# A change to a kernel

A Trainium2 kernel in raw Bass for eight cores. Each change is traced through the code before it is run; then its result is given, and at the end why.

## The inputs

From the reference program:

~~~python
kernel_name = 'mk_sandwich_d1_jaxref_2048_fb4429'
def setup_inputs(seed: int = 0):
    np.random.seed(seed)
    _w = jnp.asarray
    def _L0_attn_setup():
        import jax, jax.numpy as jnp
        import numpy as np
        DIM = 2048
        HEADS = 32
        WINDOW = 8
        B = 4
        N = 197
        def _local_mask(w, n):
            i = jnp.arange(n)[:, None]
            j = jnp.arange(n)[None, :]
            d = jnp.abs(i - j).astype(jnp.float32)
            in_win = (j >= i - w) & (j < i + w)
            return jnp.where(in_win, (w - d / 2.0) / w, 0.0)
        key = jax.random.key(seed)
        k1, k2, k3, k4 = jax.random.split(key, 4)
        x = jax.random.normal(k1, (B, N, DIM), dtype=jnp.float32)
        qkv_w = jax.random.normal(k2, (3 * DIM, DIM), dtype=jnp.float32) * 0.02
        proj_w = jax.random.normal(k3, (DIM, DIM), dtype=jnp.float32) * 0.02
        proj_b = jax.random.normal(k4, (DIM,), dtype=jnp.float32) * 0.02
        return {'x': x, 'qkv_w': qkv_w, 'proj_w': proj_w, 'proj_b': proj_b}
    _L0_attn_in = _L0_attn_setup()
    def _L0_ffn_setup():
        import jax, jax.numpy as jnp
        import numpy as np
        D_IN = 2048
        D_OUT = 2048
        EPS = 1e-05
        key = jax.random.key(seed)
        k_x, k_w = jax.random.split(key)
        x = jax.random.normal(k_x, (8, 2048, D_IN), dtype=jnp.float32)
        weight = jax.random.normal(k_w, (D_OUT, D_IN), dtype=jnp.float32)
        gamma = jnp.ones((D_OUT,), dtype=jnp.float32)
        beta = jnp.zeros((D_OUT,), dtype=jnp.float32)
        ln_weight = jnp.ones((D_IN,), dtype=jnp.float32)
        ln_bias = jnp.zeros((D_IN,), dtype=jnp.float32)
        return {'x': x, 'weight': weight, 'gamma': gamma, 'beta': beta, 'ln_weight': ln_weight, 'ln_bias': ln_bias}
    _L0_ffn_in = _L0_ffn_setup()
    _d = {
        "L0_attn_x": _L0_attn_in["x"],
        "L0_attn_qkv_w": _L0_attn_in["qkv_w"],
        "L0_attn_proj_w": _L0_attn_in["proj_w"],
        "L0_attn_proj_b": _L0_attn_in["proj_b"],
        "L0_ffn_weight": _L0_ffn_in["weight"],
        "L0_ffn_gamma": _L0_ffn_in["gamma"],
        "L0_ffn_beta": _L0_ffn_in["beta"],
        "L0_ffn_ln_weight": _L0_ffn_in["ln_weight"],
        "L0_ffn_ln_bias": _L0_ffn_in["ln_bias"],
    }
    _x0 = _d["L0_attn_x"]
    _d["L0_attn_x"] = jax.random.normal(jax.random.fold_in(jax.random.key(seed), 1), (1, 8192, 2048), dtype=_x0.dtype)
    del _x0
    return _d
~~~

## The kernel

This version passes the check below. Parts that the changes do not touch are left out, as marked.

~~~python
import numpy as np
import ml_dtypes
import concourse.bass as bass
import concourse.mybir as mybir
from concourse.bass_utils import run_bass_kernel_spmd
F32 = mybir.dt.float32
BF16 = mybir.dt.bfloat16
FP8 = mybir.dt.float8e4
U8 = mybir.dt.uint8
AF = mybir.ActivationFunctionType
ALU = mybir.AluOpType
AX = mybir.AxisListType
D = 2048
HD = 64
NCORES = 8
OWN = 1024
HALO = 8
NT = 8
TOK = OWN + 2 * HALO
KWIN = 144
KG = 347
SW = NT * KWIN
PSTEP = 5 * 128
NEG = -1.0e30
EPS = 1e-5
SEQ = 8192
NB = 512
HALFW = 8 * NB
FULLW = 16 * NB
VROW = 8 * 128
V_ITEMS = ([(0, vt) for vt in range(8)] + [(0, 8)] + [(1, vt) for vt in range(8)]
           + [(2, vt) for vt in range(8)] + [(2, 8)] + [(3, vt) for vt in range(8)])
STEPS = 64
LAG_S = 3
LAG_T = LAG_S + 3
QUERIES = 2 * KWIN
ACT_APPLIES = (0, 5, 7)
LEAD = 1
FFN0 = 1 + NT - LEAD
SLOTS = FFN0 + NT
NBANK = 6
HS = 1024
ATT_STRIPS = 27
class Count:
    def __init__(self, nc, name):
        self.sem = nc.alloc_semaphore(name)
        self.n = 0
    def on(self, inst):
        self.n += 1
        inst.then_inc(self.sem, 1)
        return self.n
def build_program():
    nc = bass.Bass("TRN2", target_bir_lowering=False)
    x_hbm = nc.dram_tensor("x_shard", [OWN + 2 * HALO, D], F32, kind="ExternalInput").ap()
    qk_strips = nc.dram_tensor("qk_strips", [32, 128, 16, 128], F32, kind="ExternalInput").ap()
    v_w = nc.dram_tensor("v_w", [4, 128, FULLW], F32, kind="ExternalInput").ap()
    proj_wt = nc.dram_tensor("proj_wt", [4, 128, FULLW], F32, kind="ExternalInput").ap()
    ffn_wt = nc.dram_tensor("ffn_wt", [D, D], F32, kind="ExternalInput").ap()
    bias_bc = nc.dram_tensor("bias_bc", [3, 128, D], F32, kind="ExternalInput").ap()
    lnwb_bc = nc.dram_tensor("lnwb_bc", [2, 128, D], BF16, kind="ExternalInput").ap()
    masks = nc.dram_tensor("masks", [2, 128, SW], BF16, kind="ExternalInput").ap()
    ident_in = nc.dram_tensor("ident", [128, 128], BF16, kind="ExternalInput").ap()
    y_hbm = nc.dram_tensor("y_scratch", [OWN, D], F32, kind="Internal").ap()
    sc_scr = nc.dram_tensor("sc_scr", [1], F32, kind="Internal").ap()
    out_hbm = nc.dram_tensor("out", [OWN, D], F32, kind="ExternalOutput").ap()
    def sem(name):
        return nc.alloc_semaphore(name)
    base = (nc.sbuf_base + 63) // 64 * 64
    at_small = base
# ... lines 70 to 72 left out
    at_lnT = at_wp + 32768
    at_v = at_lnT + 32 * TOK
    at_f = at_v + 16 * VROW * 2
    size_f = 69760
    nc.alloc_sbuf_tensor("arena", [128, at_f + size_f - nc.sbuf_base], U8)
    def place(name, cols, dtype, at, rows=128):
        return nc.alloc_sbuf_tensor_at(name, [rows, cols], dtype, offset=at)
    ident = place("identb", 128, BF16, at_small)
    rolled = place("rolledb", 128, BF16, at_small + 256)
    tst = place("tst", NT * 16, F32, at_small + 512)
    amaxc = place("amaxc", 32, F32, at_small + 1024)
    bnst = place("bnst", 9 * 24, F32, at_small + 1152)
# ... lines 85 to 103 left out
    VTOK = place("VTOK", 16 * VROW, BF16, at_v)
# ... lines 105 to 109 left out
    pstrip = place("pstrip", 2 * PSTEP, BF16, at_f + 49280)
    vhal = place("vhal", NB, F32, at_f + 60032, rows=64)
    QT = place("QT", 2 * OWN, BF16, at_f + 51840)
    tstrip = place("tstrip", 12 * KWIN, F32, at_f + 55936)
    ptbuf = place("ptbuf", 8 * 128, BF16, at_f + 62848)
    ptail = place("ptail", 2 * 64, BF16, at_f + 64896)
    maskm = place("maskm", SW, BF16, at_f + 65152)
    maskb = place("maskb", SW, BF16, at_f + 67456)
    lnw = place("lnw", D, BF16, at_f + 8192)
    lnb = place("lnb", D, BF16, at_f + 12288)
    ymid = place("ymid", D, F32, at_f + 49152)
# ... lines 121 to 128 left out
    attnT3 = attnT[:].rearrange("p (k c) -> p k c", c=OWN)
# ... lines 130 to 132 left out
    banks = [nc.alloc_psum_tensor(f"bank{i}", [128, NB], F32) for i in range(8)]
    vbanks = banks[0:4]
    tpx = [banks[4][:].bitcast(BF16), banks[5][:].bitcast(BF16)]
    qkbanks = banks[0:3]
    sbanks = banks[3:5]
    tbank = banks[5][:].bitcast(BF16)
    obank = banks[6]
    mbanks = [banks[7], banks[2], banks[0], banks[1], banks[3], banks[4]]
    tpe = [banks[5][:].bitcast(BF16), banks[6][:].bitcast(BF16)]
    ident_in_sem = sem("ident_in")
    consts = sem("consts")
    var_ready = sem("x_var_ready")
    padded = sem("padded")
# ... lines 146 to 160 left out
    def xs(u):
        slot = (u - 1) % 5
        if u == 0:
            return xhalo[:]
        return xbuf[:, slot * D:(slot + 1) * D] if slot < 3 else (xbuf3 if slot == 3 else xbuf4)[:]
    def x_rows(u):
        return 2 * HALO if u == 0 else 128
    def x_applied(u):
        count = len([i for i in range(u + 1) if (i in ACT_APPLIES) == (u in ACT_APPLIES)])
        return (applied_s if u in ACT_APPLIES else applied_v), count
    def ls(u):
        return lnbf[:, u % 2 * D:(u % 2 + 1) * D]
    def mvc(u, i, n=1):
        return mv[:, 4 * u + i:4 * u + i + n]
    def x_evac(u, half):
        src = tpx[half].rearrange("p (k c) -> p k c", c=128)
        parts = [(0, 0, 8), (8, 8 + OWN, 8)] if u == 0 else [(0, 8 + 128 * (u - 1), 128)]
        return [(lnT3[:, half * 8:(half + 1) * 8, do:do + wd], src[:, :, so:so + wd]) for so, do, wd in parts]
    def v_evac(n):
        ng, vt = V_ITEMS[n]
        return (VTOK4[:, 4 * ng:4 * ng + 4, vt, :], vbanks[n % 4][:].rearrange("p (h c) -> p h c", c=128))
    def v_end(ng, b, h2):
        p0 = 32 * (2 * (b % 2) + h2)
        return Vt4[p0:p0 + 16, 4 * ng:4 * ng + 4, b // 2, 64 * h2:64 * h2 + 64]
    def v_by_dve(n):
        return V_ITEMS[n][1] == 8 or n % 2 == 0
    def v_evacuated(n):
        count = len([i for i in range(n + 1) if v_by_dve(i) == v_by_dve(n)])
        return (v_evv if v_by_dve(n) else v_evs), count
# ... lines 190 to 202 left out
    exped = sem("exped")
    recip = sem("recip")
    normed = sem("normed")
    p_tr = sem("p_transposed")
    p_ev = sem("p_evacuated")
    o_mm = sem("o_mm")
    o_evv = sem("o_evacuated_v")
    o_evs = sem("o_evacuated_s")
    fw_in = [sem("f_w_in0"), sem("f_w_in1")]
    signed = sem("f_signed")
    amaxed = sem("f_amaxed")
    def step(g):
        return 0 <= g < STEPS
    def wslot(n):
        return wbf[:, (n % 4) * D:(n % 4 + 1) * D]
    def qt(ph):
        return QT[:, (ph % 2) * OWN:(ph % 2 + 1) * OWN]
    def ktz(ph):
        return KTz[:, (ph % 2) * 2 * TOK:(ph % 2 + 1) * 2 * TOK].rearrange("p (h c) -> p h c", c=TOK)
    def ts(g):
        return tstrip[:, (g % 3) * 4 * KWIN:(g % 3 + 1) * 4 * KWIN]
    def ts3(g):
        return ts(g).rearrange("p (u c) -> p u c", c=KWIN)
    def pu(g):
        return pstrip[:, (g % 2) * PSTEP:(g % 2) * PSTEP + 512].rearrange("p (u c) -> p u c", c=128)
    def p_ends(g):
        return pstrip[:, (g % 2) * PSTEP + 512:(g % 2 + 1) * PSTEP]
    def pt(g):
        return ptbuf[:, (g % 2) * 512:(g % 2 + 1) * 512]
    def pt_end(g, i):
        return ptail[64 * i:64 * i + 64, (g % 2) * 64 + 32 * i:(g % 2) * 64 + 32 * i + 32].rearrange(
            "p (h c) -> p h c", c=16)
    def window(mask_, g, i):
        b = 2 * (g % 4) + i
        return mask_[:, b * KWIN:(b + 1) * KWIN][:, None, :].broadcast_to([128, 2, KWIN])
    def neg_max(g):
        return soft[:, (g % 4) * 12:(g % 4) * 12 + 4]
    def total(g):
        return soft[:, (g % 4) * 12 + 4:(g % 4) * 12 + 8]
    def rtotal(g):
        return soft[:, (g % 4) * 12 + 8:(g % 4) * 12 + 12]
    def done_groups(G, half):
        return [n for n in range(5 * STEPS // 4) if step(G) and (16 * n + 15) // 10 == 2 * G + half]
    def o_out(g, h2):
        ph, i = divmod(g, 4)
        return (attnT[h2 * 64:h2 * 64 + 64, ph * OWN + 256 * i:ph * OWN + 256 * i + 256]
                .rearrange("p (b c) -> p b c", c=128),
                obank[h2 * 64:h2 * 64 + 64, :].rearrange("p (b h c) -> p b h c", h=2, c=128)[:, :, h2, :])
    def fw_strip(i):
        return ffn_wt[(i // 2) * 128:(i // 2 + 1) * 128, (i % 2) * HS:(i % 2 + 1) * HS]
    def fw_slot(i):
        return fwstage[:, (i % 2) * HS:(i % 2 + 1) * HS]
    def fw_sign(i):
        return Wf[:, (i // 2) * 2 * VROW + (i % 2) * HS:(i // 2) * 2 * VROW + (i % 2 + 1) * HS]
    def att_strip(G):
        kc, odd = divmod(G - 11, 4)
        i = 2 * kc + odd // 2
        return i if kc >= 0 and odd % 2 == 0 and i < ATT_STRIPS else None
    lead = [("p", t_, ng) for t_, ng in ((0, 0), (0, 1), (1, 0), (1, 1), (2, 0), (2, 1), (0, 2), (0, 3))]
    rest = [("p", t_, ng) for t_ in range(LEAD, NT) for ng in range(4) if ("p", t_, ng) not in lead]
    ffn = [("f", t_, ng) for t_ in range(NT) for ng in range(4)]
    order = lead + rest + ffn
    gidx = {g: i for i, g in enumerate(order)}
    early = [(i, kc) for i in range(4) for kc in range(14)]
    wp_in = [sem(f"p_w_in{ng}") for ng in range(4)]
    projb_in = sem("projb_in")
    lnp_in = [sem("lnw_in"), sem("lnb_in")]
# ... lines 270 to 281 left out
    y_out = sem("t_y_out")
    y_sq = sem("t_y_sq")
    xn_made = sem("t_xn_made")
    half_tr = sem("t_half_transposed")
    tev_v = sem("t_tr_evac_v")
    tev_s = sem("t_tr_evac_s")
    col_max = sem("t_col_max")
    all_max = sem("t_all_max")
    max_out = sem("t_max_out")
    max_in = sem("t_max_in")
    y_in = [sem("t_y_in0"), sem("t_y_in1")]
# ... lines 293 to 302 left out
    out_made = sem("t_out_made")
# ... lines 304 to 306 left out
    def sc(t_, i, n=1):
        return tst[:, t_ * 16 + i:t_ * 16 + i + n]
    def at(t_):
        return abuf[:, (t_ % 3) * D:(t_ % 3 + 1) * D]
    def xb(t_):
        return xnb[:, (t_ % 2) * D:(t_ % 2 + 1) * D]
    def ft(t_):
        return fbuf[:, (t_ % 3) * D:(t_ % 3 + 1) * D]
    def yt(t_):
        return ybuf[:, (t_ % 2) * D:(t_ % 2 + 1) * D]
    def bank(i):
        return mbanks[i % NBANK][:]
    def halfT(t_, half):
        return (attnT3[:, half * 8:(half + 1) * 8, 128 * t_:128 * t_ + 128],
                tpe[half].rearrange("p (k c) -> p k c", c=128))
    def block(ap, ng):
        return ap[:, ng * NB:(ng + 1) * NB]
    def tail_strips(s):
        return range(ATT_STRIPS + 3 * (s - 1), min(32, ATT_STRIPS + 3 * s)) if s >= 1 else range(0)
    def job(j):
        return 0 <= j < NT
    def turned(s):
        return s - 3 if job(s - 3) else None
    with nc.Block() as blk:
        @blk.sync
        def _(q):
            q.dma_start(out=xhalo[0:8, :], in_=x_hbm[0:8, :]).then_inc(x_in[0], 16)
            q.dma_start(out=xhalo[8:16, :], in_=x_hbm[OWN + HALO:OWN + 2 * HALO, :]).then_inc(x_in[0], 16)
            q.dma_start(out=ident[:], in_=ident_in).then_inc(ident_in_sem, 16)
            q.wait_ge(*x_applied(7))
            q.wait_ge(*x_applied(8))
            q.dma_start(out=maskm[:], in_=masks[0]).then_inc(mask_in[0], 16)
            q.dma_start(out=maskb[:], in_=masks[1]).then_inc(mask_in[1], 16)
            q.dma_start(out=projb[:], in_=bias_bc[0]).then_inc(projb_in, 16)
            for i in range(32):
                if i >= 2:
                    q.wait_ge(signed, i - 1)
                    q.wait_ge(amaxed, i - 1)
                q.dma_start(out=fw_slot(i), in_=fw_strip(i)).then_inc(fw_in[i % 2], 16)
            q.wait_ge(all_max, 1)
            q.dma_start(out=sc_scr[None, :], in_=srow[:]).then_inc(max_out, 16)
            q.wait_ge(max_out, 16)
            q.dma_start(out=scalev[:], in_=sc_scr[None, :].to_broadcast((128, 1))).then_inc(max_in, 16)
            q.wait_ge(bank_mm, gidx[("p", NT - 1, 3)] + 1)
            q.dma_start(out=gam[:], in_=bias_bc[1]).then_inc(gb_in[0], 16)
            q.dma_start(out=bet[:], in_=bias_bc[2]).then_inc(gb_in[1], 16)
            for t_ in range(NT):
                q.wait_ge(y_out, 16 * (t_ + 1))
                if t_ >= 2:
                    q.wait_ge(out_made, t_ - 1)
                q.dma_start(out=yt(t_), in_=y_hbm[128 * t_:128 * t_ + 128, :]).then_inc(y_in[t_ % 2], 16)
            for ng in range(4):
                q.wait_ge(out_made, NT + ng)
                q.dma_start(out=block(out_hbm[OWN - 128:OWN, :], ng), in_=block(ft(NT - 1), ng)).then_inc(last_out, 16)
            q.wait_ge(last_out, 64)
        @blk.gpsimd
        def _(g_):
            def load_x(u):
                if u >= 6:
                    g_.wait_ge(*x_applied(u - 5))
                g_.dma_start(out=xs(u), in_=x_hbm[HALO + 128 * (u - 1):HALO + 128 * u, :]).then_inc(x_in[u], 16)
            def load_quarter(i):
                c0 = i * 4 * NB
                g_.dma_start(out=vwbf[:, c0:c0 + 4 * NB], in_=v_w[0][:, c0:c0 + 4 * NB]).then_inc(vq_in[i], 16)
            def load_v(ng):
                g_.dma_start(out=vwbf[:, (ng % 2) * FULLW:(ng % 2 + 1) * FULLW], in_=v_w[ng]
                             ).then_inc(vw_in[ng - 1], 16)
            def load_strip(n):
                if n >= 4:
                    g_.wait_ge(group_mm, 5 * (n // 2 - 1))
                g_.dma_start(out=wslot(n), in_=qk_strips[n // 2 + 16 * (n % 2)].rearrange("p k c -> p (k c)")
                             ).then_inc(qk_in[n % 4], 16)
            def load_proj(ng):
                g_.dma_start(out=Wp[:, ng * FULLW:(ng + 1) * FULLW], in_=proj_wt[ng]).then_inc(wp_in[ng], 16)
            def bias(g, i):
                g_.wait_ge(masked, 2 * g + i + 1)
                g_.tensor_add(ts3(g)[:, 2 * i:2 * i + 2, :], ts3(g)[:, 2 * i:2 * i + 2, :],
                              window(maskb, g, i)).then_inc(biased, 1)
# ... lines 385 to 420 left out
            for G in range(STEPS + LAG_T):
# ... lines 422 to 424 left out
                if G == STEPS:
                    g_.wait_ge(group_mm, 5 * STEPS // 4)
                    load_proj(2)
                    load_proj(3)
# ... lines 429 to 431 left out
                if step(r_):
                    g_.wait_ge(recip, r_ + 1)
                    if r_ >= 2:
                        g_.wait_ge(p_tr, r_ - 1)
                    g_.tensor_mul(p_ends(r_).rearrange("p (u c) -> p u c", c=32)[:, :, 0:16], ts3(r_)[:, :, 128:KWIN],
                                  rtotal(r_)[:, :, None].broadcast_to([128, 4, 16]))
                    g_.tensor_mul(pu(r_), ts3(r_)[:, :, 0:128],
                                  rtotal(r_)[:, :, None].broadcast_to([128, 4, 128])).then_inc(normed, 1)
                if step(g):
                    bias(g, 0)
# ... lines 442 to 462 left out
        def _(t):
# ... lines 464 to 474 left out
            def v_bank_free(n):
                if n >= 4:
                    t.wait_ge(*v_evacuated(n - 4))
            def v_part(n, i):
                v_tile(n, 4 * i, 4 * i + 4)
            def v_tile(n, k0, k1):
                ng, vt = V_ITEMS[n]
                if k0 == 0:
                    if vt == 0 and ng:
                        t.wait_ge(vw_in[ng - 1], 16)
                    t.wait_ge(tx_v, min(vt + 1, 8) + 1)
                    t.wait_ge(tx_s, min(vt + 1, 8) + 1)
                    v_bank_free(n)
                if n == 0:
                    t.wait_ge(vq_in[k0 // 4], 16)
                for kc in range(k0, k1):
                    last = t.matmul(vbanks[n % 4][:], lnT[:, kc * TOK + 128 * vt:kc * TOK + 128 * vt + 128],
                                    vwbf[:, (ng % 2) * FULLW + kc * NB:(ng % 2) * FULLW + (kc + 1) * NB],
                                    start=(kc == 0), stop=(kc == 15))
                if k1 == 16:
                    last.then_inc(tile_mm, 1)
            def v_halos(n):
                ng = V_ITEMS[n][0]
                t.wait_ge(vw_in[ng], 16)
                t.wait_ge(tx_v, 9)
                t.wait_ge(tx_s, 9)
                v_bank_free(n)
                for k8 in range(8):
                    for q in range(4):
                        kc = q // 2 * 8 + k8
                        last = t.matmul(vbanks[n % 4][32 * q:32 * q + 2 * HALO, :],
                                        lnT[:, kc * TOK + OWN:kc * TOK + OWN + 2 * HALO],
                                        vwbf[:, (q % 2) * FULLW + kc * NB:(q % 2) * FULLW + (kc + 1) * NB],
                                        start=(k8 == 0), stop=(k8 == 7))
                last.then_inc(tile_mm, 1)
            def qk(n0, n1):
                for n in range(n0, n1):
                    gg, kc = divmod(n, 16)
                    ph, gi = divmod(gg, 5)
                    is_k, c0, wd = groups[gi]
                    if kc == 0:
                        if gi < 2:
                            t.wait_ge(qk_in[(2 * ph + gi) % 4], 16 * ((2 * ph + gi) // 4 + 1))
                        if gg < 3:
                            t.wait_ge(*v_evacuated([32, 33, 30][gg]))
                        else:
                            p0, g0 = divmod(gg - 3, 5)
                            if groups[g0][0]:
                                t.wait_ge(k_evv, 3 * p0 + k_through[g0])
                                t.wait_ge(k_evs, 3 * p0 + k_through[g0])
                            else:
                                t.wait_ge(q_ev, 2 * p0 + q_through[g0])
                    last = t.matmul(qkbanks[gg % 3][:, 0:wd],
                                    wslot(2 * ph + is_k)[:, kc * 128:(kc + 1) * 128],
                                    lnT[:, kc * TOK + c0:kc * TOK + c0 + wd],
                                    start=(kc == 0), stop=(kc == 15))
                    if kc == 15:
                        last.then_inc(group_mm, 1)
            def scores(g, i):
                ph, b = g // 4, 2 * (g % 4) + i
                t.wait_ge(q_ev, 2 * ph + b // 4 + 1)
                t.wait_ge(k_evv, 3 * ph + (128 * b + KWIN - 1) // KG + 1)
                t.wait_ge(k_evs, 3 * ph + (128 * b + KWIN - 1) // KG + 1)
                if 2 * g + i >= 2:
                    t.wait_ge(masked, 2 * g + i - 1)
                elif i == 0:
                    t.wait_ge(*v_evacuated(31))
                t.matmul(sbanks[i][:, 0:QUERIES], qt(ph)[:, 128 * b:128 * b + 128],
                         ktz(ph)[:, :, 128 * b:128 * b + KWIN], start=True, stop=True).then_inc(score_mm, 1)
            def transposes(g):
                t.wait_ge(normed, g + 1)
                if g:
                    t.wait_ge(p_ev, g)
                for u in range(4):
                    t.transpose(tbank[:, u * 128:u * 128 + 128], pu(g)[:, u, :], ident[:])
                last = t.transpose(tbank[:, 512:640], p_ends(g), rolled[:])
                last.then_inc(p_tr, 1)
            def values(g):
                ph = g // 4
                t.wait_ge(p_ev, g + 1)
                if g == 0:
                    t.wait_ge(vt_made, 56)
                else:
                    t.wait_ge(o_evv, g)
                    t.wait_ge(o_evs, g)
                for i in range(2):
                    t.matmul(obank[:, i * 256:i * 256 + 256], VTOK4[:, ph, 2 * (g % 4) + i, :],
                             pt(g)[:, i * 256:i * 256 + 256], start=(i == 0), stop=False)
                last = t.matmul(obank[:].rearrange("p (u c) -> p u c", c=128)[:, :, 112:128], Vt4[:, ph, g % 4, :],
                                ptail[:, (g % 2) * 64:(g % 2) * 64 + 64], start=False, stop=True)
                last.then_inc(o_mm, 1)
            def tail_mm(i, k0, k1):
                stage, t_, ng = order[i]
                for kc in range(k0, k1):
                    if i < 4 and kc in (0, 14, 15):
                        t.wait_ge(o_evv, 4 * max(kc + 1, 14))
                        t.wait_ge(o_evs, 4 * max(kc + 1, 14))
                    if kc == 0:
                        if stage == "p" and t_ < 3:
                            t.wait_ge(wp_in[ng], 16)
                        if i >= NBANK:
                            t.wait_ge(evacd, i - NBANK + 1)
                        elif i == 1 or i == 3:
                            t.wait_ge(k_evv, 45 + k_through[i + 1])
                            t.wait_ge(k_evs, 45 + k_through[i + 1])
                        elif i == 2:
                            t.wait_ge(q_ev, 32)
                        elif i >= 4:
                            t.wait_ge(masked, 2 * STEPS + i - 5)
                    rhs = (Wp[:, (ng * 16 + kc) * NB:(ng * 16 + kc + 1) * NB] if stage == "p"
                           else Wf[:, kc * 2 * VROW + ng * NB:kc * 2 * VROW + (ng + 1) * NB])
                    last = t.matmul(bank(i), attnT[:, kc * OWN + 128 * t_:kc * OWN + 128 * t_ + 128], rhs,
                                    start=(kc == 0), stop=(kc == 15))
                if k1 == 16:
                    last.then_inc(bank_mm, 1)
            t.wait_ge(ident_in_sem, 16)
            x_transposes(0)
            x_transposes(1)
# ... lines 593 to 630 left out
                    v_halos(n)
                else:
                    v_tile(n, 0, 16)
            t.wait_ge(padded, 4)
            for G in range(STEPS + LAG_T):
                g, h = G - LAG_S, G - LAG_T
                def between(part):
                    if step(G):
                        qk(20 * G + 5 * part, 20 * G + 5 * part + 5)
                    else:
                        p = 4 * (G - STEPS) + part
                        for i, kc in early[p * 56 // (4 * LAG_T):(p + 1) * 56 // (4 * LAG_T)]:
                            tail_mm(i, kc, kc + 1)
                if step(h):
                    transposes(h)
                between(0)
                if step(g):
                    scores(g, 0)
# ... lines 649 to 652 left out
                between(3)
                if step(h):
                    values(h)
            for i in range(4):
                tail_mm(i, 14, 16)
            for i in range(4, len(lead)):
                tail_mm(i, 0, 16)
            for s_ in range(1, SLOTS):
                stage, t_ = ("p", s_ - 1 + LEAD) if s_ < FFN0 else ("f", s_ - FFN0)
                if s_ == FFN0:
                    t.wait_ge(signed, 32)
                if stage == "f":
                    t.wait_ge(tev_v, t_ + 1)
                    t.wait_ge(tev_s, t_ + 1)
                for ng in range(4):
                    if gidx[(stage, t_, ng)] >= len(lead):
                        tail_mm(gidx[(stage, t_, ng)], 0, 16)
                    j = turned(s_)
                    if ng == 0 and j is not None:
                        t.wait_ge(xn_made, j + 1)
                        for half in range(2):
                            if j:
                                t.wait_ge(tev_v if half == 0 else tev_s, j)
                            for k8 in range(8):
                                kc = half * 8 + k8
                                last = t.transpose(tpe[half][:, k8 * 128:(k8 + 1) * 128],
                                                   xb(j)[:, kc * 128:(kc + 1) * 128], ident[:])
                            last.then_inc(half_tr, 1)
        @blk.scalar
        def _(s):
            def x_copy(u):
                s.wait_ge(half_tx, 2 * u + 2)
                for dst, src in x_evac(u, 1):
                    last = s.copy(dst, src)
                last.then_inc(tx_s, 1)
            def v_copy(n):
                s.wait_ge(tile_mm, n + 1)
                if V_ITEMS[n][1] == 8:
                    if n > 8:
                        s.wait_ge(*v_evacuated(8))
                    for i in range(2):
                        s.copy(vhal[32 * i:32 * i + 2 * HALO, :],
                               vbanks[n % 4][64 + 32 * i:64 + 32 * i + 2 * HALO, :]).then_inc(v_half, 1)
                    return
                dst, src = v_evac(n)
                s.copy(dst, src).then_inc(v_evs, 1)
            def k_copy(gg):
                ph, gi = divmod(gg, 5)
                is_k, c0, wd = groups[gi]
                if is_k:
                    s.wait_ge(group_mm, gg + 1)
                    if ph >= 2:
                        s.wait_ge(score_mm, 8 * (ph - 1))
                    s.copy(ktz(ph)[64:128, 1, c0:c0 + wd], qkbanks[gg % 3][64:128, 0:wd]).then_inc(k_evs, 1)
            def sign(i):
                if i < ATT_STRIPS:
                    s.wait_ge(o_mm, 4 * (i // 2 + 1))
                s.wait_ge(fw_in[i % 2], 16 * (i // 2 + 1))
                s.activation(fw_sign(i), fw_slot(i), AF.Sign, saturate=False).then_inc(signed, 1)
            def rstd(dst, src, n, ready, eps, scale=1.0):
                s.wait_ge(ready, n)
                s.wait_ge(s_own.sem, s_own.on(s.activation(dst, src, AF.Ln, bias=eps[:], scale=scale)))
                return s.activation(dst, dst, AF.Exp, scale=-0.5)
            def x_rstd(u):
                rstd(mvc(u, 2), mvc(u, 1), u + 1, var_ready, epsv).then_inc(rstd_ready, 1)
            def x_apply(u):
                rows = x_rows(u)
                s.wait_ge(var_ready, u + 1)
                s.wait_ge(s_own.sem, s_own.on(s.activation(mvc(u, 2)[0:rows], mvc(u, 1)[0:rows], AF.Ln,
                                                          bias=epsv[0:rows, :])))
                s.wait_ge(s_own.sem, s_own.on(s.activation(mvc(u, 2)[0:rows], mvc(u, 2)[0:rows], AF.Exp, scale=-0.5)))
                s.wait_ge(s_own.sem, s_own.on(s.activation(mvc(u, 3)[0:rows], mvc(u, 0)[0:rows], AF.Identity,
                                                          scale=mvc(u, 2)[0:rows])))
                if u >= 2:
                    s.wait_ge(half_tx, 2 * (u - 2) + 2)
                s.activation(ls(u)[0:rows, :], xs(u), AF.Identity, scale=mvc(u, 2)[0:rows],
                             bias=mvc(u, 3)[0:rows]).then_inc(applied_s, 1)
# ... lines 730 to 756 left out
            for G in range(STEPS + LAG_T + 1):
                m, h, o = G - LAG_S - 1, G - LAG_T, G - LAG_T - 1
                if step(h):
                    s.wait_ge(p_tr, h + 1)
                    if h >= 2:
                        s.wait_ge(o_mm, h - 1)
                    s.copy(pt(h), tbank[:, 0:512])
                    for i in range(2):
                        last = s.copy(pt_end(h, i), tbank[64 * i:64 * i + 64, 512:528][:, None, :].broadcast_to([64, 2, 16]))
                    last.then_inc(p_ev, 1)
                if step(o):
                    s.wait_ge(o_mm, o + 1)
                    dst, src = o_out(o, 1)
                    s.copy(dst, src).then_inc(o_evs, 1)
                for gg in done_groups(G - 1, 1):
                    k_copy(gg)
                if step(m):
                    s.wait_ge(maxed, m + 1)
                    for u in range(4):
                        last = s.activation(ts3(m)[:, u, :], ts3(m)[:, u, :], AF.Exp, bias=neg_max(m)[:, u:u + 1],
                                            accum_out=total(m)[:, u:u + 1])
                    last.then_inc(exped, 1)
                for gg in done_groups(G, 0):
                    k_copy(gg)
                if att_strip(G) is not None:
                    sign(att_strip(G))
            for s_ in range(1, SLOTS + 1):
                todo = list(tail_strips(s_))
# ... lines 785 to 824 left out
                    for ng in (2, 3):
                        s.activation(block(ft(u), ng), block(ft(u), ng), AF.Identity,
                                     bias=fin[:, 13:14]).then_inc(last_centred, 1)
                if turned(s_) is not None:
                    s.wait_ge(half_tr, 2 * turned(s_) + 2)
                    dst, src = halfT(turned(s_), 1)
                    s.copy(dst, src).then_inc(tev_s, 1)
                if job(j):
                    s.wait_ge(y_made, j + 1)
                    s.wait_ge(a_sq, j + 1)
# ... lines 835 to 839 left out
        def _(v):
            def then(inst):
                v.wait_ge(v_own.sem, v_own.on(inst))
# ... lines 843 to 854 left out
            def x_apply(u):
                if u >= 2:
                    v.wait_ge(half_tx, 2 * (u - 2) + 2)
                v.wait_ge(rstd_ready, len([i for i in range(u + 1) if i not in ACT_APPLIES]))
                v.tensor_scalar(ls(u), xs(u), mvc(u, 0), mvc(u, 2), ALU.subtract, ALU.mult).then_inc(applied_v, 1)
            def x_copy(u):
                v.wait_ge(half_tx, 2 * u + 1)
                for dst, src in x_evac(u, 0):
                    last = v.tensor_copy(dst, src)
                last.then_inc(tx_v, 1)
            def v_copy(n):
                ng, vt = V_ITEMS[n]
                v.wait_ge(tile_mm, n + 1)
                if vt == 8:
                    v.wait_ge(vt_clear, 1)
                    for i in range(2):
                        v.wait_ge(v_half, 2 * (n // 16) + i + 1)
                        rows = slice(32 * i, 32 * i + 2 * HALO)
                        for h2 in range(2):
                            cols = slice(64 * h2, 64 * h2 + 64)
                            last = v.tensor_add(v_end(ng + i, 7, h2),
                                                vbanks[n % 4][rows, :].rearrange("p (h c) -> p h c", c=128)[:, :, cols],
                                                vhal[rows, :].rearrange("p (h c) -> p h c", c=128)[:, :, cols])
                    last.then_inc(v_evv, 1)
                    return
                dst, src = v_evac(n)
                v.tensor_copy(dst, src).then_inc(v_evv, 1)
# ... lines 882 to 897 left out
            def amax(i):
                v.wait_ge(fw_in[i % 2], 16 * (i // 2 + 1))
                v.reduce_max(amaxc[:, i:i + 1], fw_slot(i), axis=AX.X,
                             apply_absolute_value=True).then_inc(amaxed, 1)
# ... lines 902 to 928 left out
            x_copy(7)
            x_apply(8)
            x_copy(8)
            v.wait_ge(ident_in_sem, 16)
            v.tensor_copy(rolled[:, 0:16], ident[:, 112:128])
            v.tensor_copy(rolled[:, 16:128], ident[:, 0:112]).then_inc(padded, 1)
            v_copy(6)
            v.memset(KTz[:], 0.0).then_inc(padded, 1)
            v.memset(pstrip[:], 0.0).then_inc(padded, 1)
            v.memset(ptail[:], 0.0).then_inc(padded, 1)
            for n in range(8, len(V_ITEMS)):
                if v_by_dve(n):
                    v_copy(n)
            v.wait_ge(padded, 4)
            v.wait_ge(mask_in[0], 16)
            for G in range(STEPS + LAG_T + 1):
                g, m, r_, h = G - LAG_S, G - LAG_S - 1, G - LAG_S - 2, G - LAG_T - 1
                if step(r_):
                    v.wait_ge(exped, r_ + 1)
                    v.reciprocal(rtotal(r_), total(r_)).then_inc(recip, 1)
                for gg in done_groups(G - 1, 1):
                    qk_copy(gg)
                if step(h):
                    v.wait_ge(o_mm, h + 1)
                    dst, src = o_out(h, 0)
                    v.tensor_copy(dst, src).then_inc(o_evv, 1)
                if step(g):
                    mask(g, 0)
# ... lines 957 to 988 left out
            for s_ in range(1, SLOTS + 1):
                j, c, u, p = s_ - 1, s_ - 2, s_ - FFN0, s_ - FFN0 - 1
                def take(ng):
                    if s_ < FFN0:
                        if ng == 0 and s_ >= 3:
                            v.wait_ge(y_out, 16 * (s_ - 2))
                        if ("p", s_, ng) not in lead:
                            evac(s_, ng)
                    elif s_ < SLOTS:
                        evac_ffn(u, ng)
                    if u == NT - 1:
                        v.wait_ge(evacd, gidx[("f", u, ng)] + 1)
                        v.scalar_tensor_tensor(block(ft(u), ng), block(ft(u), ng), 1.0, block(bet, ng), ALU.mult, ALU.add,
                                               accum_out=fin[:, ng:ng + 1]).then_inc(last_made, 1)
                if s_ == 3:
                    v.wait_ge(amaxed, 32)
                    v.reduce_max(colmax[:], amaxc[:, 0:32], axis=AX.X).then_inc(col_max, 1)
                if job(c):
                    v.wait_ge(y_sq, c + 1)
                    then(v.scalar_tensor_tensor(ymid[:], at(c), sc(c, 11), lnw[:], ALU.subtract, ALU.mult))
                    v.wait_ge(y_rstd, c + 1)
                    if c >= 2:
                        v.wait_ge(half_tr, 2 * (c - 2) + 2)
                    v.scalar_tensor_tensor(xb(c), ymid[:], sc(c, 12), lnb[:], ALU.mult, ALU.add).then_inc(xn_made, 1)
                if s_ == FFN0:
                    v.wait_ge(max_in, 16)
# ... lines 1015 to 1061 left out
                    v.wait_ge(f_rstd, p + 1)
                    then(v.tensor_mul(sc(p, 15), sc(p, 15), sc(p, 14)))
                    v.tensor_scalar(sc(p, 15), sc(p, 15), sc(p, 8), -1.0, ALU.add, ALU.mult).then_inc(f_bias, 1)
                if turned(s_) is not None:
                    v.wait_ge(half_tr, 2 * turned(s_) + 1)
                    dst, src = halfT(turned(s_), 0)
                    v.tensor_copy(dst, src).then_inc(tev_v, 1)
                take(1)
                take(2)
                if job(j):
                    v.wait_ge(y_made, j + 1)
                    stats_of(sc(j, 9), sc(j, 10), sc(j, 11), sc(j, 12), y_sq, j + 1, y_var)
                if job(p):
                    v.wait_ge(y_in[p % 2], 16 * (p // 2 + 1))
                    v.wait_ge(f_normed, p + 1)
                    v.tensor_add(ft(p), ft(p), yt(p)).then_inc(out_made, 1)
                take(3)
                if 0 <= u < NT - 1:
# ... lines 1080 to 1083 left out
_NC_CACHE = {}
def column_blocks(w):
    return np.ascontiguousarray(w.T.reshape(16, 128, 4, NB).transpose(2, 1, 0, 3).reshape(4, 128, FULLW))
# ... lines 1087 to 1107 left out
    ident = np.eye(128, dtype=bf)
# ... lines 1109 to 1149 left out
~~~

## The check

Each version is built for the chip and then run in the instruction-level simulator with its race detector on. The run must end, and the outputs must be finite and agree with the reference within bounds. A version can fail by a data race, a semaphore race, a deadlock, NaN or inf, wrong values, a read of memory that it has not written, or a refusal by the build. The simulator fills memory that was never written with NaN and refuses most reads of bytes that still belong to an earlier tile.

## Change 1, to the kernel above

~~~diff
--- before.py
+++ after.py
@@ -32,13 +32,13 @@
            + [(2, vt) for vt in range(8)] + [(2, 8)] + [(3, vt) for vt in range(8)])
 STEPS = 64
 LAG_S = 3
-LAG_T = LAG_S + 3
+LAG_T = LAG_S + 4
 QUERIES = 2 * KWIN
 ACT_APPLIES = (0, 5, 7)
 LEAD = 1
 FFN0 = 1 + NT - LEAD
 SLOTS = FFN0 + NT
-NBANK = 6
+NBANK = 8
 HS = 1024
 ATT_STRIPS = 27
 class Count:
@@ -73,12 +73,11 @@
     at_lnT = at_wp + 32768
     at_v = at_lnT + 32 * TOK
     at_f = at_v + 16 * VROW * 2
-    size_f = 69760
+    size_f = 70272
     nc.alloc_sbuf_tensor("arena", [128, at_f + size_f - nc.sbuf_base], U8)
     def place(name, cols, dtype, at, rows=128):
         return nc.alloc_sbuf_tensor_at(name, [rows, cols], dtype, offset=at)
     ident = place("identb", 128, BF16, at_small)
-    rolled = place("rolledb", 128, BF16, at_small + 256)
     tst = place("tst", NT * 16, F32, at_small + 512)
     amaxc = place("amaxc", 32, F32, at_small + 1024)
     bnst = place("bnst", 9 * 24, F32, at_small + 1152)
@@ -111,10 +110,10 @@
     vhal = place("vhal", NB, F32, at_f + 60032, rows=64)
     QT = place("QT", 2 * OWN, BF16, at_f + 51840)
     tstrip = place("tstrip", 12 * KWIN, F32, at_f + 55936)
-    ptbuf = place("ptbuf", 8 * 128, BF16, at_f + 62848)
-    ptail = place("ptail", 2 * 64, BF16, at_f + 64896)
-    maskm = place("maskm", SW, BF16, at_f + 65152)
-    maskb = place("maskb", SW, BF16, at_f + 67456)
+    ptbuf = place("ptbuf", 2 * PSTEP, BF16, at_f + 62848)
+    ptail = place("ptail", 2 * 64, BF16, at_f + 65408)
+    maskm = place("maskm", SW, BF16, at_f + 65664)
+    maskb = place("maskb", SW, BF16, at_f + 67968)
     lnw = place("lnw", D, BF16, at_f + 8192)
     lnb = place("lnb", D, BF16, at_f + 12288)
     ymid = place("ymid", D, F32, at_f + 49152)
@@ -135,10 +134,8 @@
     tpx = [banks[4][:].bitcast(BF16), banks[5][:].bitcast(BF16)]
     qkbanks = banks[0:3]
     sbanks = banks[3:5]
-    tbank = banks[5][:].bitcast(BF16)
     obank = banks[6]
-    mbanks = [banks[7], banks[2], banks[0], banks[1], banks[3], banks[4]]
-    tpe = [banks[5][:].bitcast(BF16), banks[6][:].bitcast(BF16)]
+    mbanks = [banks[7], banks[2], banks[0], banks[1], banks[3], banks[4], banks[5], banks[6]]
     ident_in_sem = sem("ident_in")
     consts = sem("consts")
     var_ready = sem("x_var_ready")
@@ -203,7 +200,7 @@
     exped = sem("exped")
     recip = sem("recip")
     normed = sem("normed")
-    p_tr = sem("p_transposed")
+    p_tr = [sem("p_transposed0"), sem("p_transposed1")]
     p_ev = sem("p_evacuated")
     o_mm = sem("o_mm")
     o_evv = sem("o_evacuated_v")
@@ -227,8 +224,10 @@
         return pstrip[:, (g % 2) * PSTEP:(g % 2) * PSTEP + 512].rearrange("p (u c) -> p u c", c=128)
     def p_ends(g):
         return pstrip[:, (g % 2) * PSTEP + 512:(g % 2 + 1) * PSTEP]
+    def p_all(g):
+        return pstrip[:, (g % 2) * PSTEP:(g % 2 + 1) * PSTEP]
     def pt(g):
-        return ptbuf[:, (g % 2) * 512:(g % 2 + 1) * 512]
+        return ptbuf[:, (g % 2) * PSTEP:(g % 2 + 1) * PSTEP]
     def pt_end(g, i):
         return ptail[64 * i:64 * i + 64, (g % 2) * 64 + 32 * i:(g % 2) * 64 + 32 * i + 32].rearrange(
             "p (h c) -> p h c", c=16)
@@ -263,7 +262,7 @@
     ffn = [("f", t_, ng) for t_ in range(NT) for ng in range(4)]
     order = lead + rest + ffn
     gidx = {g: i for i, g in enumerate(order)}
-    early = [(i, kc) for i in range(4) for kc in range(14)]
+    early = [(i, kc) for i in range(6) for kc in range(14)]
     wp_in = [sem(f"p_w_in{ng}") for ng in range(4)]
     projb_in = sem("projb_in")
     lnp_in = [sem("lnw_in"), sem("lnb_in")]
@@ -282,9 +281,7 @@
     y_out = sem("t_y_out")
     y_sq = sem("t_y_sq")
     xn_made = sem("t_xn_made")
-    half_tr = sem("t_half_transposed")
-    tev_v = sem("t_tr_evac_v")
-    tev_s = sem("t_tr_evac_s")
+    xn_tr = [sem(f"t_xn_transposed{j}") for j in range(NT)]
     col_max = sem("t_col_max")
     all_max = sem("t_all_max")
     max_out = sem("t_max_out")
@@ -316,17 +313,12 @@
         return ybuf[:, (t_ % 2) * D:(t_ % 2 + 1) * D]
     def bank(i):
         return mbanks[i % NBANK][:]
-    def halfT(t_, half):
-        return (attnT3[:, half * 8:(half + 1) * 8, 128 * t_:128 * t_ + 128],
-                tpe[half].rearrange("p (k c) -> p k c", c=128))
     def block(ap, ng):
         return ap[:, ng * NB:(ng + 1) * NB]
     def tail_strips(s):
         return range(ATT_STRIPS + 3 * (s - 1), min(32, ATT_STRIPS + 3 * s)) if s >= 1 else range(0)
     def job(j):
         return 0 <= j < NT
-    def turned(s):
-        return s - 3 if job(s - 3) else None
     with nc.Block() as blk:
         @blk.sync
         def _(q):
@@ -338,23 +330,42 @@
             q.dma_start(out=maskm[:], in_=masks[0]).then_inc(mask_in[0], 16)
             q.dma_start(out=maskb[:], in_=masks[1]).then_inc(mask_in[1], 16)
             q.dma_start(out=projb[:], in_=bias_bc[0]).then_inc(projb_in, 16)
-            for i in range(32):
-                if i >= 2:
-                    q.wait_ge(signed, i - 1)
-                    q.wait_ge(amaxed, i - 1)
+            for i in range(2):
                 q.dma_start(out=fw_slot(i), in_=fw_strip(i)).then_inc(fw_in[i % 2], 16)
+            for g in range(STEPS):
+                q.wait_ge(normed, g + 1)
+                if g >= 2:
+                    q.wait_ge(o_mm, g - 1)
+                q.dma_start_transpose(out=pt(g).rearrange("p (u c) -> p u c", c=128), in_=p_all(g)).then_inc(p_tr[g % 2], 16)
+            for i in range(ATT_STRIPS + 2, 32):
+                q.wait_ge(signed, i - 1)
+                q.wait_ge(amaxed, i - 1)
+                q.dma_start(out=fw_slot(i), in_=fw_strip(i)).then_inc(fw_in[i % 2], 16)
+            def turn(j):
+                q.wait_ge(xn_made, j + 1)
+                q.dma_start_transpose(out=attnT3[:, :, 128 * j:128 * j + 128], in_=xb(j)).then_inc(xn_tr[j], 16)
+            def load_y(t_):
+                q.wait_ge(y_out, 16 * (t_ + 1))
+                if t_ >= 2:
+                    q.wait_ge(out_made, t_ - 1)
+                q.dma_start(out=yt(t_), in_=y_hbm[128 * t_:128 * t_ + 128, :]).then_inc(y_in[t_ % 2], 16)
+            turn(0)
+            turn(1)
             q.wait_ge(all_max, 1)
             q.dma_start(out=sc_scr[None, :], in_=srow[:]).then_inc(max_out, 16)
             q.wait_ge(max_out, 16)
             q.dma_start(out=scalev[:], in_=sc_scr[None, :].to_broadcast((128, 1))).then_inc(max_in, 16)
+            for j in range(2, 6):
+                turn(j)
             q.wait_ge(bank_mm, gidx[("p", NT - 1, 3)] + 1)
             q.dma_start(out=gam[:], in_=bias_bc[1]).then_inc(gb_in[0], 16)
             q.dma_start(out=bet[:], in_=bias_bc[2]).then_inc(gb_in[1], 16)
-            for t_ in range(NT):
-                q.wait_ge(y_out, 16 * (t_ + 1))
-                if t_ >= 2:
-                    q.wait_ge(out_made, t_ - 1)
-                q.dma_start(out=yt(t_), in_=y_hbm[128 * t_:128 * t_ + 128, :]).then_inc(y_in[t_ % 2], 16)
+            load_y(0)
+            load_y(1)
+            turn(6)
+            turn(7)
+            for t_ in range(2, NT):
+                load_y(t_)
             for ng in range(4):
                 q.wait_ge(out_made, NT + ng)
                 q.dma_start(out=block(out_hbm[OWN - 128:OWN, :], ng), in_=block(ft(NT - 1), ng)).then_inc(last_out, 16)
@@ -432,7 +443,7 @@
                 if step(r_):
                     g_.wait_ge(recip, r_ + 1)
                     if r_ >= 2:
-                        g_.wait_ge(p_tr, r_ - 1)
+                        g_.wait_ge(p_tr[r_ % 2], 16 * (r_ // 2))
                     g_.tensor_mul(p_ends(r_).rearrange("p (u c) -> p u c", c=32)[:, :, 0:16], ts3(r_)[:, :, 128:KWIN],
                                   rtotal(r_)[:, :, None].broadcast_to([128, 4, 16]))
                     g_.tensor_mul(pu(r_), ts3(r_)[:, :, 0:128],
@@ -541,14 +552,6 @@
                     t.wait_ge(*v_evacuated(31))
                 t.matmul(sbanks[i][:, 0:QUERIES], qt(ph)[:, 128 * b:128 * b + 128],
                          ktz(ph)[:, :, 128 * b:128 * b + KWIN], start=True, stop=True).then_inc(score_mm, 1)
-            def transposes(g):
-                t.wait_ge(normed, g + 1)
-                if g:
-                    t.wait_ge(p_ev, g)
-                for u in range(4):
-                    t.transpose(tbank[:, u * 128:u * 128 + 128], pu(g)[:, u, :], ident[:])
-                last = t.transpose(tbank[:, 512:640], p_ends(g), rolled[:])
-                last.then_inc(p_tr, 1)
             def values(g):
                 ph = g // 4
                 t.wait_ge(p_ev, g + 1)
@@ -566,7 +569,7 @@
             def tail_mm(i, k0, k1):
                 stage, t_, ng = order[i]
                 for kc in range(k0, k1):
-                    if i < 4 and kc in (0, 14, 15):
+                    if i < 6 and kc in (0, 14, 15):
                         t.wait_ge(o_evv, 4 * max(kc + 1, 14))
                         t.wait_ge(o_evs, 4 * max(kc + 1, 14))
                     if kc == 0:
@@ -579,7 +582,10 @@
                             t.wait_ge(k_evs, 45 + k_through[i + 1])
                         elif i == 2:
                             t.wait_ge(q_ev, 32)
-                        elif i >= 4:
+                        elif i == 7:
+                            t.wait_ge(o_evv, STEPS)
+                            t.wait_ge(o_evs, STEPS)
+                        elif i == 4 or i == 5:
                             t.wait_ge(masked, 2 * STEPS + i - 5)
                     rhs = (Wp[:, (ng * 16 + kc) * NB:(ng * 16 + kc + 1) * NB] if stage == "p"
                            else Wf[:, kc * 2 * VROW + ng * NB:kc * 2 * VROW + (ng + 1) * NB])
@@ -631,7 +637,7 @@
                     v_halos(n)
                 else:
                     v_tile(n, 0, 16)
-            t.wait_ge(padded, 4)
+            t.wait_ge(padded, 3)
             for G in range(STEPS + LAG_T):
                 g, h = G - LAG_S, G - LAG_T
                 def between(part):
@@ -639,10 +645,8 @@
                         qk(20 * G + 5 * part, 20 * G + 5 * part + 5)
                     else:
                         p = 4 * (G - STEPS) + part
-                        for i, kc in early[p * 56 // (4 * LAG_T):(p + 1) * 56 // (4 * LAG_T)]:
+                        for i, kc in early[p * 84 // (4 * LAG_T):(p + 1) * 84 // (4 * LAG_T)]:
                             tail_mm(i, kc, kc + 1)
-                if step(h):
-                    transposes(h)
                 between(0)
                 if step(g):
                     scores(g, 0)
@@ -653,31 +657,19 @@
                 between(3)
                 if step(h):
                     values(h)
-            for i in range(4):
+            for i in range(6):
                 tail_mm(i, 14, 16)
-            for i in range(4, len(lead)):
+            for i in range(6, len(lead)):
                 tail_mm(i, 0, 16)
             for s_ in range(1, SLOTS):
                 stage, t_ = ("p", s_ - 1 + LEAD) if s_ < FFN0 else ("f", s_ - FFN0)
                 if s_ == FFN0:
                     t.wait_ge(signed, 32)
                 if stage == "f":
-                    t.wait_ge(tev_v, t_ + 1)
-                    t.wait_ge(tev_s, t_ + 1)
+                    t.wait_ge(xn_tr[t_], 16)
                 for ng in range(4):
                     if gidx[(stage, t_, ng)] >= len(lead):
                         tail_mm(gidx[(stage, t_, ng)], 0, 16)
-                    j = turned(s_)
-                    if ng == 0 and j is not None:
-                        t.wait_ge(xn_made, j + 1)
-                        for half in range(2):
-                            if j:
-                                t.wait_ge(tev_v if half == 0 else tev_s, j)
-                            for k8 in range(8):
-                                kc = half * 8 + k8
-                                last = t.transpose(tpe[half][:, k8 * 128:(k8 + 1) * 128],
-                                                   xb(j)[:, kc * 128:(kc + 1) * 128], ident[:])
-                            last.then_inc(half_tr, 1)
         @blk.scalar
         def _(s):
             def x_copy(u):
@@ -757,12 +749,11 @@
             for G in range(STEPS + LAG_T + 1):
                 m, h, o = G - LAG_S - 1, G - LAG_T, G - LAG_T - 1
                 if step(h):
-                    s.wait_ge(p_tr, h + 1)
+                    s.wait_ge(p_tr[h % 2], 16 * (h // 2 + 1))
                     if h >= 2:
                         s.wait_ge(o_mm, h - 1)
-                    s.copy(pt(h), tbank[:, 0:512])
                     for i in range(2):
-                        last = s.copy(pt_end(h, i), tbank[64 * i:64 * i + 64, 512:528][:, None, :].broadcast_to([64, 2, 16]))
+                        last = s.copy(pt_end(h, i), pt(h)[64 * i:64 * i + 64, 624:640][:, None, :].broadcast_to([64, 2, 16]))
                     last.then_inc(p_ev, 1)
                 if step(o):
                     s.wait_ge(o_mm, o + 1)
@@ -778,6 +769,11 @@
                     last.then_inc(exped, 1)
                 for gg in done_groups(G, 0):
                     k_copy(gg)
+                if att_strip(G - 1) is not None:
+                    i = att_strip(G - 1) + 2
+                    s.wait_ge(amaxed, i - 1)
+                    s.wait_ge(signed, i - 1)
+                    s.dma_start(out=fw_slot(i), in_=fw_strip(i)).then_inc(fw_in[i % 2], 16)
                 if att_strip(G) is not None:
                     sign(att_strip(G))
             for s_ in range(1, SLOTS + 1):
@@ -825,10 +821,6 @@
                     for ng in (2, 3):
                         s.activation(block(ft(u), ng), block(ft(u), ng), AF.Identity,
                                      bias=fin[:, 13:14]).then_inc(last_centred, 1)
-                if turned(s_) is not None:
-                    s.wait_ge(half_tr, 2 * turned(s_) + 2)
-                    dst, src = halfT(turned(s_), 1)
-                    s.copy(dst, src).then_inc(tev_s, 1)
                 if job(j):
                     s.wait_ge(y_made, j + 1)
                     s.wait_ge(a_sq, j + 1)
@@ -929,9 +921,6 @@
             x_copy(7)
             x_apply(8)
             x_copy(8)
-            v.wait_ge(ident_in_sem, 16)
-            v.tensor_copy(rolled[:, 0:16], ident[:, 112:128])
-            v.tensor_copy(rolled[:, 16:128], ident[:, 0:112]).then_inc(padded, 1)
             v_copy(6)
             v.memset(KTz[:], 0.0).then_inc(padded, 1)
             v.memset(pstrip[:], 0.0).then_inc(padded, 1)
@@ -939,7 +928,7 @@
             for n in range(8, len(V_ITEMS)):
                 if v_by_dve(n):
                     v_copy(n)
-            v.wait_ge(padded, 4)
+            v.wait_ge(padded, 3)
             v.wait_ge(mask_in[0], 16)
             for G in range(STEPS + LAG_T + 1):
                 g, m, r_, h = G - LAG_S, G - LAG_S - 1, G - LAG_S - 2, G - LAG_T - 1
@@ -1008,7 +997,7 @@
                     then(v.scalar_tensor_tensor(ymid[:], at(c), sc(c, 11), lnw[:], ALU.subtract, ALU.mult))
                     v.wait_ge(y_rstd, c + 1)
                     if c >= 2:
-                        v.wait_ge(half_tr, 2 * (c - 2) + 2)
+                        v.wait_ge(xn_tr[c - 2], 16)
                     v.scalar_tensor_tensor(xb(c), ymid[:], sc(c, 12), lnb[:], ALU.mult, ALU.add).then_inc(xn_made, 1)
                 if s_ == FFN0:
                     v.wait_ge(max_in, 16)
@@ -1062,10 +1051,6 @@
                     v.wait_ge(f_rstd, p + 1)
                     then(v.tensor_mul(sc(p, 15), sc(p, 15), sc(p, 14)))
                     v.tensor_scalar(sc(p, 15), sc(p, 15), sc(p, 8), -1.0, ALU.add, ALU.mult).then_inc(f_bias, 1)
-                if turned(s_) is not None:
-                    v.wait_ge(half_tr, 2 * turned(s_) + 1)
-                    dst, src = halfT(turned(s_), 0)
-                    v.tensor_copy(dst, src).then_inc(tev_v, 1)
                 take(1)
                 take(2)
                 if job(j):
~~~

### Trace

1. The diff, hunk by hunk.
 - Constants: `LAG_T` 6→7, `NBANK` 6→8.
 - Arena +512 bytes. `rolled` goes, `ptbuf` grows, `ptail` and both masks move up 512.
 - `tbank` and `tpe` go; `mbanks` gains banks 5 and 6.
 - `p_tr` becomes two semaphores; `p_all` is new; `pt` strides by `PSTEP`.
 - `early` takes six groups. `half_tr`, `tev_v`, `tev_s`, `halfT`, `turned` go; `xn_tr[0..7]` arrives.
 - Sync: strips 0, 1 and 29–31, 64 probability transposes, eight `turn`s, reordered y loads.
 - GpSimd: the `pstrip` reuse wait.
 - PE: both transpose blocks go; bank waits for i = 4..7; 84 early matmuls; `xn_tr` wait.
 - ScalarE: `ptail` copied from `pt`; strips 2–28 issued here.
 - VectorE: `rolled` copies go, `padded` 4→3, `xb` reuse wait changes.

2. Space. `ptbuf` is 2·640·2 = 2560 bytes: 62848..65408. `ptail` is 256: ..65664. `maskm` is 1152·2 = 2304: ..67968. `maskb`: ..70272 = `size_f`. No overlap among these. The whole arena cannot be summed because `at_wp` is set in lines left out; growth is 512 bytes.

3. Do the moved bytes collide with the x buffers? The mask loads follow `x_applied(7)` and `x_applied(8)`, whose counts cover every ScalarE and VectorE application. The `ptail` memset follows `x_copy(8)`, hence `half_tx` 17, hence all x transposes. No earlier x reader remains.

4. Does the new layout hold the same values? The old `rolled` transpose put queries 112..127 of `p_ends` in columns 0..15 of its block (512:528). An unrolled transpose leaves them at 512+112 = 624, and the copy reads `624:640`. Rows are still 32u+c, since `p_all` is the four 128-column blocks followed by the ends. `values` reads columns 0:512 as before. Unused end columns stay zero from the `pstrip` memset. The values agree.

5. Is the DMA transpose legal? It is issued from SP, bf16, 128 partitions, SBUF destination. The Trainium skill requires HWDGE, a 2-byte dtype, a partition count divisible by 16 and 32-byte alignment; 62848, 1280 and 256·j are multiples of 32. `in` [128,640] goes to [128,5,128], and [128,2048] to [128,16,128]. The dtypes of `attnT` and `xnb` are on unseen lines; the removed path copied through bf16 PSUM. All transposes sit on SP, one stream, so the corruption that the skill describes for two transposing streams does not arise: ScalarE's DMAs are plain loads.

6. Probability ring, g = 0, 1, 2, 63. Transpose 0 waits `normed` 1 and bumps `p_tr[0]` to 16; ScalarE waits `16*(0+1)`. Transpose 2 waits `normed` 3 and `o_mm` 1. `o_mm` 1 means `values(0)` finished, which waited `p_ev` 1, which followed `p_tr[0]` ≥ 16. So slot 0 of `ptbuf` is free of both readers, and the two increments of one semaphore are never in flight together. GpSimd at r_=2 waits `p_tr[0]` ≥ 16·1 before overwriting `pstrip` slot 0. At 63 ScalarE waits `p_tr[1]` ≥ 16·32 = 512: 32 odd transposes give exactly that.

7. Can this ring lock? Transpose g needs `values(g-2)`, PE iteration g+5; ScalarE needs it at iteration g+7. `values(g)` runs at PE iteration g+7 after `p_ev` g+1, and needs `o_evv` g from VectorE iteration g+7 (h = G−8 = g−1). VectorE there waits `o_mm` g, from PE iteration g+6. Every edge goes back or is satisfied earlier within the iteration, as far as printed. GpSimd's own definition of `r_` is left out.

8. `padded` now has exactly three printed increments: `KTz`, `pstrip`, `ptail`. PE and VectorE wait 3. ScalarE's `k_copy` is behind `group_mm`, hence behind PE's wait. The removed `ident` wait served only `rolled`; PE keeps its own.

9. FFN strips. `att_strip` gives 0..26 at odd G 11..63. At G=12 ScalarE loads strip 2 after `amaxed` 1 and `signed` 1; at G=64 it loads 28 after 27 of each. Sync resumes at 29 after 28 of each. `sign(27)` is in tail s=1, so loads 29..31 need strips 27..29, all in that tail step. Slot reuse is protected by both readers, and `fw_in[i%2]` loads are serial through `signed`. For `sign(0)`, `o_mm` 4 comes from PE iteration 10, before ScalarE's 11; for strip 26, `o_mm` 56 comes from PE iteration 62.
 Does the new ScalarE wait on `amaxed` block VectorE? The amax calls are in lines left out. In the passing code `sign(2)` at G=15 already needed amax(0) through sync, so it lies in the attention loop; the exact iteration is not visible.

10. Banks. i = 4, 5 use banks 3, 4 and wait `masked` 127, 128: the last mask of each score bank. i = 6 uses bank 5, now idle after startup; its ScalarE reader was passed when PE waited `tx_s` 9. i = 7 uses bank 6 and waits `o_evv`, `o_evs` 64. For i ≥ 8, `evacd` ≥ i−7 frees index i−8, the same bank.

11. Early groups: 84 over 28 parts, three each. (0,0) at G=64 needs `o_evv` and `o_evs` 56, from iteration 63 on both engines. (4,0) is element 56, part 18, G=68; (5,0) is element 70, part 23, G=69. The last scores are at G=66. Groups 4 and 5 are (2,0) and (2,1), so `wp_in[0]` and `wp_in[1]` apply. Completing `kc` 14, 15 waits 60 and 64. All ordered.

12. `turn(j)` overwrites the columns of `attnT` that projection tile j read. It waits `xn_made` j+1; normalising row tile j needs all four evacuated blocks, each after its `bank_mm`. So the readers are done, though `evac` itself is left out. `xb(c)` waits `xn_tr[c-2]`, covering the DMA's read, and FFN tile t waits `xn_tr[t_]`.

13. Sync order in the tail. `turn(0)`, `turn(1)` need VectorE s=2, 3. Then `all_max` follows `col_max`, made at s=3. `turn(2)` must precede xb(4) at s=6; so `all_max` must not depend on s≥6. Its producer is in lines left out. `turn(5)` needs s=7; `bank_mm` for the last projection comes at PE s=7. `load_y(0)`, `load_y(1)` precede `turn(6)` (s=8) and `turn(7)` (top of s=9). `y_in[0]` is needed later in s=9; `load_y(2)` needs `out_made` 1 from s=9. xb(7) at s=9 needs `turn(5)`. No printed cycle.

14. Late reuse: `ymid` overlays `pstrip`. VectorE has passed `o_mm` 64, which follows transpose 63 through `p_tr` and `p_ev`. That write is ordered.

15. Weighing. The riskiest new access is sync's write of `ptbuf`, closed by `q.wait_ge(o_mm, g - 1)`; the next is `turn(j)` into `attnT`, closed by `xn_made`. The residual risk is a hang through unseen `amax` or `all_max` placement, or a builder rule on the transpose. The printed lines show no fault, so the forecast is a pass.

Verdict before the run: it passes the check (chance of passing: 79 in 100).

### Result

The version passed the check. It also gave the right result on a Trainium2 chip.

## Why change 1 passed

A near version failed with a semaphore race:

~~~text
SemaphoreRace: Activation (I-5693) waits for semaphore $149 p_transposed >= 16, which can be met by SP (I-105) (incremented it to 16) and also by SP (I-107) (incremented it to 32): on hardware the wait may pass after either.
~~~

From that version to this one:

~~~diff
--- before.py
+++ after.py
@@ -201,5 +201,5 @@
     recip = sem("recip")
     normed = sem("normed")
-    p_tr = sem("p_transposed")
+    p_tr = [sem("p_transposed0"), sem("p_transposed1")]
     p_ev = sem("p_evacuated")
     o_mm = sem("o_mm")
@@ -282,5 +282,5 @@
     y_sq = sem("t_y_sq")
     xn_made = sem("t_xn_made")
-    xn_tr = sem("t_xn_transposed")
+    xn_tr = [sem(f"t_xn_transposed{j}") for j in range(NT)]
     col_max = sem("t_col_max")
     all_max = sem("t_all_max")
@@ -337,5 +337,5 @@
                 if g >= 2:
                     q.wait_ge(o_mm, g - 1)
-                q.dma_start_transpose(out=pt(g).rearrange("p (u c) -> p u c", c=128), in_=p_all(g)).then_inc(p_tr, 16)
+                q.dma_start_transpose(out=pt(g).rearrange("p (u c) -> p u c", c=128), in_=p_all(g)).then_inc(p_tr[g % 2], 16)
             for i in range(ATT_STRIPS + 2, 32):
                 q.wait_ge(signed, i - 1)
@@ -344,5 +344,5 @@
             def turn(j):
                 q.wait_ge(xn_made, j + 1)
-                q.dma_start_transpose(out=attnT3[:, :, 128 * j:128 * j + 128], in_=xb(j)).then_inc(xn_tr, 16)
+                q.dma_start_transpose(out=attnT3[:, :, 128 * j:128 * j + 128], in_=xb(j)).then_inc(xn_tr[j], 16)
             def load_y(t_):
                 q.wait_ge(y_out, 16 * (t_ + 1))
@@ -444,5 +444,5 @@
                     g_.wait_ge(recip, r_ + 1)
                     if r_ >= 2:
-                        g_.wait_ge(p_tr, 16 * (r_ - 1))
+                        g_.wait_ge(p_tr[r_ % 2], 16 * (r_ // 2))
                     g_.tensor_mul(p_ends(r_).rearrange("p (u c) -> p u c", c=32)[:, :, 0:16], ts3(r_)[:, :, 128:KWIN],
                                   rtotal(r_)[:, :, None].broadcast_to([128, 4, 16]))
@@ -667,5 +667,5 @@
                     t.wait_ge(signed, 32)
                 if stage == "f":
-                    t.wait_ge(xn_tr, 16 * (t_ + 1))
+                    t.wait_ge(xn_tr[t_], 16)
                 for ng in range(4):
                     if gidx[(stage, t_, ng)] >= len(lead):
@@ -750,5 +750,5 @@
                 m, h, o = G - LAG_S - 1, G - LAG_T, G - LAG_T - 1
                 if step(h):
-                    s.wait_ge(p_tr, 16 * (h + 1))
+                    s.wait_ge(p_tr[h % 2], 16 * (h // 2 + 1))
                     if h >= 2:
                         s.wait_ge(o_mm, h - 1)
@@ -998,5 +998,5 @@
                     v.wait_ge(y_rstd, c + 1)
                     if c >= 2:
-                        v.wait_ge(xn_tr, 16 * (c - 1))
+                        v.wait_ge(xn_tr[c - 2], 16)
                     v.scalar_tensor_tensor(xb(c), ymid[:], sc(c, 12), lnb[:], ALU.mult, ALU.add).then_inc(xn_made, 1)
                 if s_ == FFN0:
~~~

The easiest place to break was the completion count of the SP transposes. Transpose g waits only for `normed` g+1 and, from g = 2, `o_mm` g-1, so transposes 0 and 1 can be in flight together.

In the near version both added 16 to one `p_transposed`. The message shows the result: the ScalarE wait for 16 can be met by I-105, which took the count to 16, or by I-107, which took it to 32. The Trainium skill gives the chip's side: a DMA's 16 is made of separate engine completions, and two DMAs in flight on one semaphore can fill each other's count.

Here `then_inc(p_tr[g % 2], 16)` splits the parities. Transposes on one semaphore are two apart, and `q.wait_ge(o_mm, g - 1)` orders them: `o_mm` g-1 comes from `values(g-2)`, behind `p_ev` g-1, behind ScalarE's wait on transpose g-2. The counts `16 * (h // 2 + 1)` and `16 * (r_ // 2)` fit that: 16 for h = 0, 512 for h = 63.

`xn_tr` had the same shape, since `turn(j)` waits only for `xn_made`. Now each `turn` has its own semaphore and waits for 16. The message does not name that pair.

The trace in hindsight. The forecast was right. Step 6 decided it: it derived that transpose 2 waits behind ScalarE's read of transpose 0, so "the two increments of one semaphore are never in flight together". That is the near version's fault, closed for `p_tr`. Step 12 gave `xn_tr` only data order and did not count its increments; one semaphore per `turn` with a wait for 16 leaves nothing to mix.

Step 3 holds one false inference: `half_tx` 17 does not cover all x transposes. Each tile counts twice, and ScalarE's `x_copy(8)` waits for `2 * u + 2`, which is 18, so 17 leaves the second half of tile 8 open. The pass showed no race there. Recounted: the space sums of step 2, 84 early matmuls over 28 parts, `o_mm` 4 at iteration 10.

Steps 7, 9, 12 and 13 leaned on left-out lines (`r_` in GpSimd, the amax calls, `evac`, the maker of `all_max`), and step 5 on unseen dtypes. The pass settles these doubts for the simulator; the chip run gave the right result too.

To carry over. When PE work with in-order completion is replaced by DMAs that share a running semaphore, check for each pair of successive DMAs on one semaphore whether the issuer waits for the earlier one's full count or for a consumer that waited for it; if two can be in flight and a wait counts only the earlier one, give each its own semaphore or give the issuer such a wait.
